# A change to a kernel

A Trainium2 kernel in Tile for eight cores. Each change is traced through the code before it is run; then its result is given, and at the end why.

## The reference

~~~python
import numpy as np
import jax
import jax.numpy as jnp
def _softmax(x, axis=-1):
    return jax.nn.softmax(x, axis=axis)
def _gelu(x):
    return jax.nn.gelu(x, approximate=True)
def _silu(x):
    return jax.nn.silu(x)
def _sigmoid(x):
    return jax.nn.sigmoid(x)
def _layernorm(x, axis=-1, eps=1e-05):
    m = jnp.mean(x, axis=axis, keepdims=True)
    v = jnp.var(x, axis=axis, keepdims=True)
    return (x - m) / jnp.sqrt(v + eps)
def _scatter_add(tgt, idx, src, axis=0):
    return tgt.at[idx].add(src)
def _segment_sum(src, seg, n):
    return jax.ops.segment_sum(src, seg, n)
kernel_name = 'mk_macaron_d1_jaxref_r4_bfeb35'
def setup_float32(seed: int=0):
    np.random.seed(seed)
    _w = jnp.asarray
    def _L0_attn_setup():
        import jax, jax.numpy as jnp
        import numpy as np
        B, S, D = (4, 1024, 256)
        H = 16
        HD = D // H
        def feature_map(x):
            return jnp.exp(-jnp.square(x) * 0.5)
        key = jax.random.key(0)
        ks = jax.random.split(key, 9)
        s = 1.0 / np.sqrt(D)
        return {'x': jax.random.normal(ks[0], (B, S, D), dtype=jnp.float32), 'Wq': jax.random.normal(ks[1], (D, D), dtype=jnp.float32) * s, 'bq': jax.random.normal(ks[2], (D,), dtype=jnp.float32) * s, 'Wk': jax.random.normal(ks[3], (D, D), dtype=jnp.float32) * s, 'bk': jax.random.normal(ks[4], (D,), dtype=jnp.float32) * s, 'Wv': jax.random.normal(ks[5], (D, D), dtype=jnp.float32) * s, 'bv': jax.random.normal(ks[6], (D,), dtype=jnp.float32) * s, 'Wo': jax.random.normal(ks[7], (D, D), dtype=jnp.float32) * s, 'bo': jax.random.normal(ks[8], (D,), dtype=jnp.float32) * s}
    _L0_attn_in = _L0_attn_setup()
    def _L0_ffn_setup():
        import jax, jax.numpy as jnp
        import numpy as np
        CAPACITY_FACTOR = 1.25
        key = jax.random.key(0)
        k1, k2, k3, k4 = jax.random.split(key, 4)
        B, T, D, F, E = (4, 1024, 256, 1024, 8)
        s = 0.02
        return {'x': jax.random.normal(k1, (B, T, D), dtype=jnp.float32), 'wg': jax.random.normal(k2, (D, E), dtype=jnp.float32) * s, 'W1': jax.random.normal(k3, (E, D, F), dtype=jnp.float32) * s, 'b1': jnp.zeros((E, F), dtype=jnp.float32), 'W2': jax.random.normal(k4, (E, F, D), dtype=jnp.float32) * s, 'b2': jnp.zeros((E, D), dtype=jnp.float32)}
    _L0_ffn_in = _L0_ffn_setup()
    _d = {'L0_attn_x': _L0_attn_in['x'], 'L0_attn_Wq': _L0_attn_in['Wq'], 'L0_attn_bq': _L0_attn_in['bq'], 'L0_attn_Wk': _L0_attn_in['Wk'], 'L0_attn_bk': _L0_attn_in['bk'], 'L0_attn_Wv': _L0_attn_in['Wv'], 'L0_attn_bv': _L0_attn_in['bv'], 'L0_attn_Wo': _L0_attn_in['Wo'], 'L0_attn_bo': _L0_attn_in['bo'], 'L0_ffn_wg': _L0_ffn_in['wg'], 'L0_ffn_W1': _L0_ffn_in['W1'], 'L0_ffn_b1': _L0_ffn_in['b1'], 'L0_ffn_W2': _L0_ffn_in['W2'], 'L0_ffn_b2': _L0_ffn_in['b2']}
    _x0 = _d['L0_attn_x']
    _d['L0_attn_x'] = jax.random.normal(jax.random.fold_in(jax.random.key(0), 1), (8, 512, 256), dtype=_x0.dtype)
    del _x0
    return _d
def reference_float32(L0_attn_x, L0_attn_Wq, L0_attn_bq, L0_attn_Wk, L0_attn_bk, L0_attn_Wv, L0_attn_bv, L0_attn_Wo, L0_attn_bo, L0_ffn_wg, L0_ffn_W1, L0_ffn_b1, L0_ffn_W2, L0_ffn_b2):
    def _L0_attn_ref(x, Wq, bq, Wk, bk, Wv, bv, Wo, bo):
        import jax, jax.numpy as jnp
        import numpy as np
        B, S, D = (4, 1024, 256)
        H = 16
        HD = D // H
        def feature_map(x):
            return jnp.exp(-jnp.square(x) * 0.5)
        b, s, _ = x.shape
        q = feature_map((x @ Wq + bq).reshape(b, s, H, HD))
        k = feature_map((x @ Wk + bk).reshape(b, s, H, HD))
        v = (x @ Wv + bv).reshape(b, s, H, HD)
        coeff = jnp.sum(q * k, axis=-1, keepdims=True)
        qkv = coeff * v
        out = qkv.reshape(b, s, H * HD)
        return out @ Wo + bo
    def _L0_ffn_ref(x, wg, W1, b1, W2, b2):
        import jax, jax.numpy as jnp
        import numpy as np
        CAPACITY_FACTOR = 1.25
        B, T, D = x.shape
        E = wg.shape[1]
        N = B * T
        capacity = int(N / E * CAPACITY_FACTOR) + 1
        xf = x.reshape(N, D)
        logits = xf @ wg
        scores = jax.nn.softmax(logits, axis=-1)
        top1 = jnp.argmax(scores, axis=-1)
        combine_w = jnp.take_along_axis(scores, top1[:, None], axis=1)[:, 0]
        oh = jax.nn.one_hot(top1, E, dtype=jnp.int32)
        rank = jnp.take_along_axis(jnp.cumsum(oh, axis=0), top1[:, None], axis=1)[:, 0] - 1
        valid = rank < capacity
        trash = E * capacity
        slot = jnp.where(valid, top1 * capacity + rank, trash)
        buf = jnp.zeros((E * capacity + 1, D), dtype=x.dtype).at[slot].set(xf)
        eb = buf[:E * capacity].reshape(E, capacity, D)
        h = jax.nn.gelu(jnp.einsum('ecd,edf->ecf', eb, W1) + b1[:, None, :], approximate=False)
        y = jnp.einsum('ecf,efd->ecd', h, W2) + b2[:, None, :]
        yf = y.reshape(E * capacity, D)
        gathered = yf[jnp.minimum(slot, E * capacity - 1)]
        out_flat = jnp.where(valid[:, None], gathered, 0.0) * combine_w[:, None]
        return out_flat.reshape(B, T, D)
    x = L0_attn_x
    x = x + 0.5 * _L0_ffn_ref(_layernorm(x, axis=-1), L0_ffn_wg, L0_ffn_W1, L0_ffn_b1, L0_ffn_W2, L0_ffn_b2)
    x = x + _L0_attn_ref(_layernorm(x, axis=-1), L0_attn_Wq, L0_attn_bq, L0_attn_Wk, L0_attn_bk, L0_attn_Wv, L0_attn_bv, L0_attn_Wo, L0_attn_bo)
    x = x + 0.5 * _L0_ffn_ref(_layernorm(x, axis=-1), L0_ffn_wg, L0_ffn_W1, L0_ffn_b1, L0_ffn_W2, L0_ffn_b2)
    return x
_drawn_inputs = setup_float32
def setup_float32(seed=0):
    import zlib
    import numpy as np
    out = dict(_drawn_inputs(seed))
    spreads = {'L0_ffn_b1': (0.0, 0.8), 'L0_ffn_b2': (0.0, 0.776)}
    factors = {'L0_attn_bq': 5.461,
     'L0_attn_bk': 5.699,
     'L0_attn_bo': 7.665,
     'L0_ffn_wg': 3.876,
     'L0_ffn_W1': 5.173,
     'L0_ffn_W2': 4.786}
    for name, (base, spread) in spreads.items():
        noise = np.random.default_rng([zlib.crc32(name.encode()), seed]).standard_normal(out[name].shape)
        drawn = base * np.exp(spread * noise) if base else spread * noise
        out[name] = jnp.asarray(drawn.astype(out[name].dtype))
    for name, factor in factors.items():
        out[name] = (out[name] * factor).astype(out[name].dtype)
    return out
def setup_inputs():
    return {k: jnp.asarray(v).astype(jnp.bfloat16) for k, v in setup_float32(0).items()}
def reference(**inputs):
    out = reference_float32(**{k: v.astype(jnp.float32) for k, v in inputs.items()})
    return jax.tree.map(lambda v: v.astype(jnp.bfloat16), out)
~~~

## The kernel

This version passes the check below. Parts that the changes do not touch are left out, as marked.

~~~python
from concourse import bass, mybir
from concourse.replica_groups import get_dma_mask_from_physical, logical_to_physical_core_id
from concourse.libnrt import PhysicalAddress
F32 = mybir.dt.float32
BF = mybir.dt.bfloat16
FP = mybir.dt.float16
I32 = mybir.dt.int32
ACT = mybir.ActivationFunctionType
ALU = mybir.AluOpType
AX = mybir.AxisListType
ENG = mybir.EngineType
E, D, F, T, NT, CAP = 8, 256, 1024, 512, 4, 641
W = 512
NB = 3
WF = 160
# ... lines 16 to 19 left out
def kernel(tc, ins, outs):
    nc = tc.nc
    x = ins["L0_attn_x"]
    out = outs[0]
    PE, SC, V, G = nc.tensor, nc.scalar, nc.vector, nc.gpsimd
    with (
        tc.sbuf_pool(name="const", bufs=1) as cp,
        tc.sbuf_pool(name="wk", bufs=1) as wk,
        tc.sbuf_pool(name="hp", bufs=2) as hp,
        tc.psum_pool(name="ps", bufs=1) as pp,
        tc.manual_schedule(engines={ENG.PE, ENG.Activation, ENG.DVE, ENG.Pool}),
    ):
        def bank(shape, dt, name):
            return pp.tile(shape, dt, name=name, tag="b", bufs=8)
        def fbank(name):
            return bank([128, W], F32, name)
        pidv = nc.sync.partition_id()
        x_sb = wk.tile([128, NT, D], BF, name="x_sb")
        xin = x[0].rearrange("(t p) d -> p t d", p=128)
        nc.sync.dma_start(out=x_sb[:, 0:2, :], in_=xin[:, 0:2, :])
        SC.dma_start(out=x_sb[:, 2:4, :], in_=xin[:, 2:4, :])
        wg_sb = cp.tile([128, 2, E], BF, name="wg_sb")
        SC.dma_start(out=wg_sb[:], in_=ins["L0_ffn_wg"].rearrange("(p k) e -> p k e", k=2))
        rows = cp.tile([64, 128], BF, name="rows")
# ... lines 44 to 51 stand in the diff
        def load_w1(e):
            src = ins["L0_ffn_W1"][e].rearrange("(p k) f -> p k f", k=2)
            for k in range(2):
                nc.sync.dma_start(out=w1_sb[e][:, k, :], in_=src[:, k, :])
        def load_w2(e):
            src = ins["L0_ffn_W2"][e].rearrange("(f p) d -> p f d", p=128)
            for k in range(2):
                nc.sync.dma_start(out=w2_sb[e][:, 4 * k : 4 * k + 4, :], in_=src[:, 4 * k : 4 * k + 4, :])
        load_w1(0)
        for e in range(E):
            if e + 1 < E:
                load_w1(e + 1)
            load_w2(e)
# ... lines 65 to 87 stand in the diff
        cmat = cp.tile([128, 2, D + 2], BF, name="cmat")
        for k in range(2):
            G.affine_select(out=cmat[:, k, 0:D], in_=cm0[:], pattern=[[1, D]], compare_op=ALU.not_equal,
                            fill=1.0 - 1.0 / D, base=-k, channel_multiplier=-2)
        G.memset(cmat[:, :, D : D + 2], 1.0 / D)
        iota = cp.tile([128, E, W], FP, name="iota")
# ... lines 94 to 103 stand in the diff
        pid = G.partition_id()
        sreg = {"pe": [PE.shape_register(i) for i in range(32)],
                "act": [SC.shape_register(i) for i in range(32)],
                "dve": [V.shape_register(i) for i in range(32)]}
        def bc(ap, shape):
            return ap.to_broadcast(shape)
        def rsqrt(dst, var, scale):
# ... lines 111 to 117 stand in the diff
            eq = wk.tile(SH, F32, name=f"eq{L}")
            V.tensor_tensor(out=eq[:], in0=lg, in1=bc(mx[:], SH), op=ALU.is_ge)
            V.tensor_tensor(out=eq[:], in0=eq[:], in1=bc(desc[:], SH), op=ALU.mult)
            m2 = wk.tile([128, NT, 1], F32, name=f"m2{L}")
            V.tensor_reduce(out=m2[:, :, 0], in_=eq[:], axis=AX.X, op=ALU.max)
            oh = wk.tile(SH, FP, name=f"oh{L}")
            V.tensor_tensor(out=oh[:], in0=bc(desc[:], SH), in1=bc(m2[:], SH), op=ALU.is_equal)
            step = wk.tile(SH, FP, name=f"step{L}")
            V.tensor_tensor(out=step[:], in0=bc(desc[:], SH), in1=bc(m2[:], SH), op=ALU.is_lt)
# ... lines 127 to 141 stand in the diff
            ob = wk.tile([128, NT], F32, name=f"ob{L}")
            V.tensor_reduce(out=ob[:], in_=obase[:], axis=AX.X, op=ALU.add)
            lc = wk.tile(SH, F32, name=f"lc{L}")
            V.tensor_tensor(out=lc[:], in0=lg, in1=bc(mx[:], SH), op=ALU.subtract)
            cnt = wk.tile([1, E], I32, name=f"cnt{L}")
            V.tensor_scalar(out=cnt[:], in0=pr[0:1, 0, :], scalar1=1.0, scalar2=None, op0=ALU.max)
            ohs = wk.tile(SH, F32, name=f"ohs{L}")
            V.tensor_tensor(out=ohs[:], in0=pr[:, 1 : 1 + NT, :], in1=oh[:], op=ALU.mult)
            xw = wk.tile([1, 1], I32, name=f"xw{L}")
            V.tensor_reduce(out=xw[:], in_=pr[0:1, 0, :], axis=AX.X, op=ALU.max)
            rk = wk.tile([128, NT], F32, name=f"rk{L}")
            V.tensor_reduce(out=rk[:], in_=ohs[:], axis=AX.X, op=ALU.add)
# ... lines 154 to 161 stand in the diff
            return R
        def load_counts(R, eng):
            _, vals = nc.values_load_multi_w_load_instructions(
                R["cnt"][:], engines=[eng], min_val=1, max_val=T,
                skip_runtime_bounds_check_because="a count of 512 one-hot rows, raised to at least 1")
            return vals
        def shapes(R, eng, nm):
            vals = load_counts(R, {"pe": ENG.PE, "act": ENG.Activation, "dve": ENG.DVE}[nm])
            for h in range(2):
                g = range(4 * h, 4 * h + 4)
# ... lines 172 to 184 stand in the diff
        def onehot_rest(R, P, scale):
            _, (nmax,) = nc.values_load_multi_w_load_instructions(
                R["xw"][:], engines=[ENG.Pool], min_val=0, max_val=T,
                skip_runtime_bounds_check_because="the largest count of 512 one-hot rows")
            R["nmax"] = nmax
            for lo, hi in ((WF, WG), (WG, W)):
                with tc.If(nmax > lo):
                    G.iota(iota[:, :, lo:hi], pattern=[[W, E], [1, hi - lo]], base=lo - 2048, channel_multiplier=0,
                           allow_small_or_imprecise_dtypes=True)
                    for t in range(NT):
                        kw = dict(scalar2=scale[:, t : t + 1], op1=ALU.mult) if scale is not None else dict(scalar2=None)
                        G.tensor_scalar(out=P[t][:, :, lo:hi], in0=iota[:, :, lo:hi],
                                        scalar1=R["slot"][:, t : t + 1], op0=ALU.is_equal, **kw)
        def counts(R, L):
            oh, ts = R["oh"], R["ts"]
# ... lines 200 to 203 left out
            with tc.collective(replica_groups=GROUP, shared_outs=[allc[:]], sems=1) as cc:
                (recv,) = cc.sems
                inc = cc.remote_dma_broadcast_einops(allc[:], ts[:, 0, :], remote_sem=recv,
# ... lines 207 to 209 left out
        def capacity(R, L):
            mc = wk.tile([128, 8, E], F32, name=f"mc{L}")
            G.tensor_tensor(out=mc[:], in0=R["allc"][:], in1=bc(mask8[:], [128, 8, E]), op=ALU.mult)
            for n in (4, 2, 1):
                G.tensor_tensor(out=mc[:, 0:n, :], in0=mc[:, 0:n, :], in1=mc[:, n : 2 * n, :], op=ALU.add)
            sc2 = wk.tile(SH, F32, name=f"sc2{L}")
            G.tensor_tensor(out=sc2[:], in0=R["oh"][:], in1=bc(mc[:, 0:1, :], SH), op=ALU.mult)
            for n in (4, 2, 1):
                G.tensor_tensor(out=sc2[:, :, 0:n], in0=sc2[:, :, 0:n], in1=sc2[:, :, n : 2 * n], op=ALU.add)
            gr = wk.tile([128, NT], F32, name=f"gr{L}")
            G.tensor_tensor(out=gr[:], in0=sc2[:, :, 0], in1=R["rk"][:], op=ALU.add)
            G.tensor_scalar(out=gr[:], in0=gr[:], scalar1=float(CAP), scalar2=0.5, op0=ALU.is_lt, op1=ALU.mult)
            cw = wk.tile([128, NT, 1], FP, name=f"cw{L}")
            G.tensor_tensor(out=cw[:, :, 0], in0=R["sm"][:], in1=gr[:], op=ALU.mult)
            R["cw"] = cw
        def softmax_sum(R, L):
            sc1 = wk.tile(SH, F32, name=f"sc1{L}")
            V.tensor_tensor(out=sc1[:], in0=R["oh"][:], in1=bc(R["ts"][:, 1:2, :], SH), op=ALU.mult)
            cr = wk.tile([128, NT], F32, name=f"cr{L}")
            V.tensor_reduce(out=cr[:], in_=sc1[:], axis=AX.X, op=ALU.add)
            comp = wk.tile([128, NT, 1], FP, name=f"comp{L}")
            V.tensor_tensor(out=comp[:, :, 0], in0=cr[:], in1=R["rk"][:], op=ALU.add)
            R["comp"] = comp
            sm = wk.tile([128, NT], F32, name=f"sm{L}")
            V.tensor_reduce(out=sm[:], in_=R["ex"][:], axis=AX.X, op=ALU.add)
            V.reciprocal(out=sm[:], in_=sm[:])
            R["sm"] = sm
        def row_of(col, name):
            pc = fbank("p" + name)
            for t in range(NT):
                PE.matmul(pc[:, t * 128 : (t + 1) * 128], lhsT=col[:, t, :].to_broadcast([128, 128]), rhs=idf[:],
                          start=True, stop=True, skip_group_check=True)
            r = wk.tile([128, T], FP, name=name, tag=name[:-1])
            SC.copy(out=r[:], in_=pc[:])
            return r
# ... lines 245 to 259 stand in the diff
            hook = lambda *key: hooks.get(key, lambda: None)()
            def gather_mm(e):
                for k in range(2):
                    psx[e, k] = fbank(f"psx{L}_{e}_{k}")
                    for t in range(NT):
                        PE.matmul(psx[e, k][:].shape_from_register(spe[e]), lhsT=xl(t, k),
                                  rhs=P[t][:, e, :].shape_from_register(spe[e]), start=(t == 0), stop=(t == NT - 1))
            def gather_ev(e):
                xg[e] = hp.tile([128, 2, W], BF, name=f"xg{L}_{e}", tag="xg", bufs=3)
# ... lines 269 to 271 left out
            def up(e, pr_):
                if e not in h:
                    h[e] = hp.tile([128, 8, W], BF, name=f"h{L}_{e}", tag="h")
                    h[e, 1] = hp.tile([128, NB, W], FP, name=f"hb{L}_{e}", tag="hb")
                for f in (2 * pr_, 2 * pr_ + 1):
                    ps = fbank(f"psh{L}_{e}_{f}")
                    for k in range(2):
                        PE.matmul(ps[:].shape_from_register(spe[e]), lhsT=w1_sb[e][:, k, f * 128 : (f + 1) * 128],
                                  rhs=xg[e][:, k, :].shape_from_register(spe[e]), start=(k == 0), stop=(k == 1))
                    if f < NB:
                        V.tensor_scalar(out=h[e, 1][:, f, :].shape_from_register(sdv[e]),
                                        in0=ps[:].shape_from_register(sdv[e]), scalar1=b1c(e, f), scalar2=None,
                                        op0=ALU.add)
                    else:
                        SC.activation(out=h[e][:, f, :].shape_from_register(sac[e]),
                                      in_=ps[:].shape_from_register(sac[e]), func=ACT.Gelu, bias=b1c(e, f))
            def up_last(e):
                SC.activation(out=h[e][:, 0:NB, :].shape_from_register(sac4[e]),
                              in_=h[e, 1][:].shape_from_register(sac4[e]), func=ACT.Gelu)
            def down(e, f):
                if f == FO[0]:
                    psy[e] = [fbank(f"psy{L}_{e}_{k}") for k in range(2)]
                for k in range(2):
                    PE.matmul(psy[e][k][:].shape_from_register(spe[e]), lhsT=w2_sb[e][:, f, k::2],
                              rhs=h[e][:, f, :].shape_from_register(spe[e]), start=(f == FO[0]), stop=(f == FO[-1]))
            def down_ev(e):
                for k in range(2):
                    if e == E - 1 and k == 1:
                        SC.activation(out=ysta[:, e, k, :].shape_from_register(sac[e]),
                                      in_=psy[e][k][:].shape_from_register(sac[e]), func=ACT.Identity, bias=b2c(e, k))
                    else:
                        V.tensor_scalar(out=ysta[:, e, k, :].shape_from_register(sdv[e]),
                                        in0=psy[e][k][:].shape_from_register(sdv[e]), scalar1=b2c(e, k), scalar2=None,
                                        op0=ALU.add)
                if e < E - 1:
                    G.tensor_copy(out=yc[:, :, bass.ds(R["start"][e], WF)], in_=ysta[:, e, :, 0:WF])
                if e == E - 2:
                    with tc.If(R["nmax"] > WF):
                        for u in range(E - 1):
                            G.tensor_copy(out=yc[:, :, bass.ds(R["start"][u], W)], in_=ysta[:, u, :, :])
                if e == E - 1:
                    for k in range(2):
# ... lines 314 to 328 stand in the diff
            for e in range(E):
                for i, p in enumerate(PO):
                    if e + 1 < E:
                        up(e + 1, p)
                    down(e, FO[2 * i])
                    down(e, FO[2 * i + 1])
                if e + 1 < E:
                    up_last(e + 1)
                if e + 3 < E:
                    gather_mm(e + 3)
                hook(e, "d")
                down_ev(e)
                if e + 3 < E:
                    gather_ev(e + 3)
                hook(e)
        xT = wk.tile([128, 2, T], BF, name="xT")
        pst = [bank([128, T], BF, f"pst{k}") for k in range(2)]
        for k in range(2):
            for t in range(NT):
                PE.transpose(out=pst[k][:, t * 128 : (t + 1) * 128], in_=x_sb[:, t, k::2], identity=idb[:])
        V.tensor_copy(out=xT[:, 0, :], in_=pst[0][:])
# ... lines 350 to 356 stand in the diff
                PE.matmul(psl[:, NT + 1 + k2, :], lhsT=cmat[:, k, k2:D:2], rhs=wg_sb[:, k, :], start=(k == 0),
                          stop=(k == 1), skip_group_check=True)
        for t in range(NT):
            for k in range(2):
                PE.matmul(psl[:, t, :], lhsT=xT[:, k, t * 128 : (t + 1) * 128], rhs=wg_sb[:, k, :],
                          start=(k == 0), stop=(k == 1), skip_group_check=True)
        st1 = wk.tile([128, NT, 6], F32, name="st1")
        mv1 = wk.tile([128, NT, 2], F32, name="mv1")
        for t in range(NT):
            V.bn_stats(out=st1[:, t, :], in_=x_sb[:, t, :])
        for t in range(NT):
            V.bn_aggr(out=mv1[:, t, :], in_=st1[:, t, :])
        wgs = cp.tile([128, 1, E], F32, name="wgs")
        V.tensor_copy(out=wgs[:, 0, :], in_=psl[:, NT, :])
        lg1 = wk.tile(SH, F32, name="lg1")
        V.tensor_tensor(out=lg1[:], in0=bc(mv1[:, :, 0:1], SH), in1=bc(wgs[:], SH), op=ALU.mult)
        V.tensor_tensor(out=lg1[:], in0=psl[:, 0:NT, :], in1=lg1[:], op=ALU.subtract)
# ... lines 374 to 388 stand in the diff
        for k in range(2):
            PE.transpose(out=psb[:, 64 + 8 * k : 72 + 8 * k], in_=rows2[:, k::2], identity=idb[0:8, 0:8])
        cols = cp.tile([128, 80], F32, name="cols")
# ... lines 392 to 412 stand in the diff
        HT = T // 2
        hs = [slice(0, HT), slice(HT, T)]
        accc = []
        def residual1():
            for i in range(2):
                a = bank([128, 2, HT], F32, f"accc{i}")
                for k2 in range(2):
                    for k in range(2):
# ... lines 421 to 429 stand in the diff
            psc = bank([128, D + 2], F32, f"psc{c}")
            for k in range(2):
                PE.matmul(psc[:], lhsT=yc[:, k, c * 128 : (c + 1) * 128], rhs=cmat[:, k, :], start=(k == 0),
                          stop=(k == 1), skip_group_check=True)
            eng = V.tensor_copy if c % 2 == 0 else SC.copy
            eng(out=ysc[:, c, :], in_=psc[:])
        sq = [hp.tile([128, 2, HT], BF, name=f"sqx{i}", tag="sq") for i in range(2)]
        rb = [hp.tile([128, 1, HT], F32, name=f"rb{i}", tag="rb") for i in range(2)]
        xn2 = [hp.tile([128, 2, HT], FP, name=f"xn2{i}", tag="xn2") for i in range(2)]
        s4 = [hp.tile([128, 4, HT], FP, name=f"s4{i}", tag="s4") for i in range(2)]
# ... lines 440 to 479 stand in the diff
        def a_co(i):
            pco[i] = bank([128, 2, HT], F32, f"pco{i}")
            for m in range(2):
# ... lines 483 to 495 stand in the diff
        junk = wk.tile([128, NT, D], BF, name="junk")
        def ln3(i):
            if i == 0:
                psl2[0] = bank([128, NT, E], F32, "psl2")
            for t in (2 * i, 2 * i + 1):
                for k in range(2):
                    PE.matmul(psl2[0][:, t, :], lhsT=x3b[:, k, t * 128 : (t + 1) * 128], rhs=wgc[:, k, :],
                              start=(k == 0), stop=(k == 1), skip_group_check=True)
            for t in (2 * i, 2 * i + 1):
                pcs[t] = bank([128, D], F32, f"pcs{t}")
                for k in range(2):
                    PE.matmul(pcs[t][:], lhsT=x3b[:, k, t * 128 : (t + 1) * 128], rhs=cmat[:, k, 0:D],
                              start=(k == 0), stop=(k == 1), skip_group_check=True)
        def ln3_sq(i):
            for t in (2 * i, 2 * i + 1):
                SC.activation(out=junk[:, t, :], in_=pcs[t][:], func=ACT.Square, accum_out=ssq[:, t : t + 1])
        def ln3_ev(i):
# ... lines 513 to 535 stand in the diff
                PE.matmul(pmean[:, t : t + 1], lhsT=R1["PT"][:, c, t * 128 : (t + 1) * 128], rhs=ysc[:, c, D : D + 1],
# ... lines 537 to 565 stand in the diff
                a = bank([128, D], F32, f"po{t}")
                for k in range(2):
# ... lines 568 to 576 stand in the diff
            for k in range(2):
                PE.transpose(out=pt[:, k, :], in_=yc[:, k, c * 128 : (c + 1) * 128], identity=idb[:])
            eng = V.tensor_copy if c % 2 == 0 else SC.copy
            eng(out=ys[:, c, :].rearrange("p (a k) -> p k a", k=2), in_=pt[:])
        fin = [wk.tile([128, D], BF, name=f"fin{t}") for t in range(NT)]
        every = [wk.tile([128, E, W], BF, name=f"every{t}", tag=f"P{t}") for t in range(NT)]
        for t in range(NT):
            for c in range(NT):
                PE.matmul(po[t][:], lhsT=R2["PT"][:, c, t * 128 : (t + 1) * 128], rhs=ys[:, c, :], start=False,
                          stop=(c == NT - 1), skip_group_check=True)
            if t % 2 == 0:
                V.tensor_scalar(out=fin[t][:], in0=po[t][:], scalar1=mean2[:, t, :], scalar2=None, op0=ALU.add)
            else:
                SC.activation(out=fin[t][:], in_=po[t][:], func=ACT.Identity, bias=mean2[:, t, :])
        with tc.collective(replica_groups=GROUP, shared_outs=[v[:, :, 0:D] for v in every], sems=NT) as cc:
            for arm in tc.SwitchCoreId([ENG.Pool], n=128):
                r = arm.logical % 8
                first = arm.logical - r
                phys = [logical_to_physical_core_id(first + i, arm.node_id_4) for i in range(8)]
                dst = PhysicalAddress.from_phys(phys[0])
                masks = [get_dma_mask_from_physical(p, phys[0]) for p in phys]
                for t in range(NT):
                    cc.remote_dma(every[t][:, r, 0:D], fin[t][:], remote_sem=cc.sems[t], pid=dst.pnc,
                                  routing_id=dst.rid, dma_engine_mask=masks[r])
                if r == 0:
                    for t in range(NT):
                        cc.wait_inc(cc.sems[t], sum(bin(m).count("1") for m in masks), acquire=[every[t][:, :, 0:D]])
# ... lines 604 to 607 left out
~~~

## The check

Each version is built for the chip and then run in the instruction-level simulator with its race detector on. The run must end, and the outputs must be finite and agree with the reference within bounds. A version can fail by a data race, a semaphore race, a deadlock, NaN or inf, wrong values, a read of memory that it has not written, or a refusal by the build. The simulator fills memory that was never written with NaN and refuses most reads of bytes that still belong to an earlier tile. Tile gives a tile its slot at its first write; tiles of one tag take their slots in the order in which the code first writes them, while other ready work may be reordered; a deadlock over slots is found when the kernel is built.

## Change 1, to the kernel above

~~~diff
--- before.py
+++ after.py
@@ -44,8 +44,11 @@
         SC.dma_start(out=rows[:], in_=ins["L0_ffn_b1"].rearrange("e (f p) -> (e f) p", p=128))
         rows2 = cp.tile([8, D], BF, name="rows2")
         SC.dma_start(out=rows2[:], in_=ins["L0_ffn_b2"][:, :])
-        rows3 = cp.tile([6, 128], BF, name="rows3")
-        rows4 = cp.tile([1, D], BF, name="rows4")
+        ones2 = cp.tile([128, D], FP, name="ones2")
+        V.memset(ones2[:], 1.0)
+        ones = ones2[:, 0:128]
+        brow = cp.tile([128, 4, D], BF, name="brow")
+        V.memset(brow[:].rearrange("p a b -> p (a b)").bitcast(F32), 0.0)
         w1_sb = [cp.tile([128, 2, F], BF, name=f"w1_{e}") for e in range(E)]
         w2_sb = [cp.tile([128, 8, D], BF, name=f"w2_{e}") for e in range(E)]
         wa = {n: cp.tile([128, 2, D], BF, name="wa_" + n) for n in "qkvo"}
@@ -65,23 +68,20 @@
         for n in "qkv":
             nc.sync.dma_start(out=wa[n][:], in_=ins["L0_attn_W" + n].rearrange("(p k) f -> p k f", k=2))
         nc.sync.dma_start(out=wa["o"][:], in_=ins["L0_attn_Wo"].rearrange("(k p) f -> p k f", p=128))
-        for i, n in enumerate(("q", "k", "v")):
-            nc.sync.dma_start(out=rows3[2 * i : 2 * i + 2, :], in_=ins["L0_attn_b" + n].rearrange("(k p) -> k p", p=128))
-        nc.sync.dma_start(out=rows4[:], in_=ins["L0_attn_bo"].rearrange("(o d) -> o d", o=1))
+        for i, n in enumerate("qkvo"):
+            nc.sync.dma_start(out=brow[0:1, i, :], in_=ins["L0_attn_b" + n].rearrange("(o d) -> o d", o=1))
         SC.preload_act_table_set("natural_log_exp_and_others")
-        ones = cp.tile([128, 128], FP, name="ones")
-        V.memset(ones[:], 1.0)
         cm0 = cp.tile([128, D], BF, name="cm0")
         V.memset(cm0[:], -1.0 / D)
         eps = cp.tile([128, 1], F32, name="eps")
         V.memset(eps[:], 1e-5)
         idf = cp.tile([128, 128], FP, name="idf")
-        G.affine_select(out=idf[:], in_=ones[:], pattern=[[-1, 128]], compare_op=ALU.is_equal,
+        G.affine_select(out=idf[:], in_=ones, pattern=[[-1, 128]], compare_op=ALU.is_equal,
                         fill=0.0, base=0, channel_multiplier=1)
         desc = cp.tile([128, 1, E], F32, name="desc")
         G.iota(desc[:, 0, :], pattern=[[-1, E]], base=E, channel_multiplier=0, allow_small_or_imprecise_dtypes=True)
         tri = cp.tile([128, 128], FP, name="tri")
-        G.affine_select(out=tri[:], in_=ones[:], pattern=[[1, 128]], compare_op=ALU.is_gt,
+        G.affine_select(out=tri[:], in_=ones, pattern=[[1, 128]], compare_op=ALU.is_gt,
                         fill=0.0, base=0, channel_multiplier=-1)
         base_f = cp.tile([128, 1, E], F32, name="base_f")
         G.iota(base_f[:, 0, :], pattern=[[W, E]], base=-2048, channel_multiplier=0, allow_small_or_imprecise_dtypes=True)
@@ -94,10 +94,10 @@
         G.iota(iota[:, :, 0:WF], pattern=[[W, E], [1, WF]], base=-2048, channel_multiplier=0,
                allow_small_or_imprecise_dtypes=True)
         tri8 = cp.tile([128, 8, 8], F32, name="tri8")
-        G.affine_select(out=tri8[:], in_=ones[:, 0:64].rearrange("p (a b) -> p a b", b=8),
+        G.affine_select(out=tri8[:], in_=ones2[:, 0:64].rearrange("p (a b) -> p a b", b=8),
                         pattern=[[1, 8], [-1, 8]], compare_op=ALU.is_gt, fill=0.0, base=0, channel_multiplier=0)
         ysta = wk.tile([128, E, 2, W], BF, name="ysta")
-        G.memset(ysta[:, :, :, 0:WF].bitcast(F32), 0.0)
+        G.memset(ysta[:].bitcast(F32), 0.0)
         idb = cp.tile([128, 128], BF, name="idb")
         V.tensor_copy(out=idb[:], in_=idf[:])
         yc = wk.tile([128, 2, 2 * W], BF, name="yc")
@@ -111,7 +111,7 @@
             SC.activation(out=dst, in_=var, func=ACT.Ln, bias=eps[:], scale=scale)
             SC.activation(out=dst, in_=dst, func=ACT.Exp, scale=-0.5)
         SH = [128, NT, E]
-        def route(lg, L):
+        def route(lg, rstd, L):
             R = {}
             mx = wk.tile([128, NT, 1], F32, name=f"mx{L}")
             V.tensor_reduce(out=mx[:, :, 0], in_=lg, axis=AX.X, op=ALU.max)
@@ -127,15 +127,15 @@
             pr = bank([128, 1 + NT, E], F32, f"pr{L}")
             pst_ = bank([128, 1, E], F32, f"pstep{L}")
             for t in range(NT):
-                PE.matmul(pr[:, 0, :], lhsT=ones[:], rhs=oh[:, t, :], start=(t == 0), stop=(t == NT - 1),
+                PE.matmul(pr[:, 0, :], lhsT=ones, rhs=oh[:, t, :], start=(t == 0), stop=(t == NT - 1),
                           skip_group_check=True)
             for t in range(NT):
                 o = pr[:, 1 + t, :]
                 for u in range(t):
-                    PE.matmul(o, lhsT=ones[:], rhs=oh[:, u, :], start=(u == 0), stop=False, skip_group_check=True)
+                    PE.matmul(o, lhsT=ones, rhs=oh[:, u, :], start=(u == 0), stop=False, skip_group_check=True)
                 PE.matmul(o, lhsT=tri[:], rhs=oh[:, t, :], start=(t == 0), stop=True, skip_group_check=True)
             for t in range(NT):
-                PE.matmul(pst_[:, 0, :], lhsT=ones[:], rhs=step[:, t, :], start=(t == 0), stop=(t == NT - 1),
+                PE.matmul(pst_[:, 0, :], lhsT=ones, rhs=step[:, t, :], start=(t == 0), stop=(t == NT - 1),
                           skip_group_check=True)
             obase = wk.tile(SH, F32, name=f"obase{L}")
             V.tensor_tensor(out=obase[:], in0=oh[:], in1=bc(base_f[:], SH), op=ALU.mult)
@@ -154,8 +154,9 @@
             slot = wk.tile([128, NT], F32, name=f"slot{L}")
             sti = wk.tile([1, E], I32, name=f"sti{L}")
             ts = wk.tile([128, 2, E], F32, name=f"ts{L}")
+            V.tensor_tensor(out=lc[:], in0=lc[:], in1=bc(rstd[:].unsqueeze(2), SH), op=ALU.mult)
+            V.tensor_tensor(out=slot[:], in0=rk[:], in1=ob[:], op=ALU.add)
             V.tensor_copy(out=ts[:, 0, :], in_=pr[:, 0, :])
-            V.tensor_tensor(out=slot[:], in0=rk[:], in1=ob[:], op=ALU.add)
             V.tensor_copy(out=sti[:], in_=pst_[0:1, 0, :])
             V.tensor_copy(out=ts[:, 1, :], in_=pst_[:, 0, :])
             R.update(oh=oh, slot=slot, rk=rk, lg=lg, mx=mx, lc=lc, cnt=cnt, xw=xw, sti=sti, ts=ts)
@@ -172,13 +173,12 @@
                 eng.move_shape([sreg[nm][i] for i in g], [[(1, vals[i])] for i in g])
                 if nm == "act":
                     eng.move_shape([sreg[nm][8 + i] for i in g], [[(1, vals[i]), (W, NB)] for i in g])
-        def softmax_terms(R, rstd, L):
-            V.tensor_tensor(out=R["lc"][:], in0=R["lc"][:], in1=bc(rstd[:].unsqueeze(2), SH), op=ALU.mult)
+        def softmax_terms(R, L):
             R["ex"] = wk.tile(SH, F32, name=f"ex{L}")
             SC.activation(out=R["ex"][:], in_=R["lc"][:], func=ACT.Exp)
             SC.preload_act_table(ACT.Gelu)
-        def onehot(R, P, scale, es):
-            for t in range(NT):
+        def onehot(R, P, scale, es, ts=range(NT)):
+            for t in ts:
                 kw = dict(scalar2=scale[:, t : t + 1], op1=ALU.mult) if scale is not None else dict(scalar2=None)
                 V.tensor_scalar(out=P[t][:, es, 0:WF], in0=iota[:, es, 0:WF],
                                 scalar1=R["slot"][:, t : t + 1], op0=ALU.is_equal, **kw)
@@ -245,15 +245,16 @@
         def comp_rows(R, L):
             cb = row_of(R["comp"], f"compb{L}")
             R["PT"] = wk.tile([128, NT, T], FP, name=f"PT{L}", tag="PT")
+            eng = V if L == 1 else G
             for c in range(NT):
-                G.tensor_scalar(out=R["PT"][:, c, :], in0=cb[:], scalar1=pcol[:, c : c + 1], scalar2=None,
+                eng.tensor_scalar(out=R["PT"][:, c, :], in0=cb[:], scalar1=pcol[:, c : c + 1], scalar2=None,
                                 op0=ALU.is_equal)
         def cw_rows(R, L):
             R["cwb"] = row_of(R["cw"], f"cwb{L}")
         def weigh(R, cs):
             for c in cs:
                 V.tensor_tensor(out=R["PT"][:, c, :], in0=R["PT"][:, c, :], in1=R["cwb"][:], op=ALU.mult)
-        def experts(R, P, xl, L, hooks):
+        def experts(R, P, scale, xl, L, hooks):
             spe, sdv = sreg["pe"], sreg["dve"]
             sac, sac4 = sreg["act"][0:8], sreg["act"][8:16]
             xg, h, psx, psy = {}, {}, {}, {}
@@ -314,15 +315,21 @@
                         V.tensor_copy(out=yc[:, k, bass.ds(R["last"], W)], in_=ysta[:, e, k, :])
             FO = [4, 5, 3, 6, 7, 0, 1, 2]
             PO = [0, 2, 1, 3]
+            onehot(R, P, scale, slice(0, 2))
+            shapes(R, V, "dve")
             gather_mm(0)
+            gather_mm(1)
+            onehot(R, P, scale, slice(2, 5), (0, 1))
             gather_ev(0)
-            gather_mm(1)
             gather_ev(1)
+            hook("first")
+            onehot(R, P, scale, slice(2, 5), (2, 3))
             for p in PO:
                 up(0, p)
             up_last(0)
             gather_mm(2)
             gather_ev(2)
+            onehot(R, P, scale, slice(5, 8))
             _, (R["last"],) = nc.values_load_multi_w_load_instructions(
                 R["sti"][:, E - 1 : E], engines=[ENG.DVE], min_val=0, max_val=T,
                 skip_runtime_bounds_check_because="a prefix sum of one-hot counts over 512 rows")
@@ -350,7 +357,7 @@
         SC.copy(out=xT[:, 1, :], in_=pst[1][:])
         psl = bank([128, 2 * NT, E], F32, "psl1")
         for k in range(2):
-            PE.matmul(psl[:, NT, :], lhsT=ones[:], rhs=wg_sb[:, k, :], start=(k == 0), stop=(k == 1),
+            PE.matmul(psl[:, NT, :], lhsT=ones, rhs=wg_sb[:, k, :], start=(k == 0), stop=(k == 1),
                       skip_group_check=True)
         for k2 in range(2):
             for k in range(2):
@@ -374,15 +381,16 @@
         wgc = cp.tile([128, 2, E], FP, name="wgc")
         rstd1 = wk.tile([128, NT], F32, name="rstd1")
         rsqrt(rstd1[:], mv1[:, :, 1], 1.0)
-        R1 = route(lg1[:], 1)
-        shapes(R1, PE, "pe")
+        nb1 = wk.tile([128, NT], F32, name="nb1")
+        V.scalar_tensor_tensor(out=nb1[:], in0=mv1[:, :, 0], scalar=-1.0, in1=rstd1[:], op0=ALU.mult, op1=ALU.mult)
         xn1 = wk.tile([128, NT, D], FP, name="xn1")
         for t in range(NT):
-            G.tensor_scalar(out=xn1[:, t, :], in0=x_sb[:, t, :], scalar1=mv1[:, t, 0:1],
-                            scalar2=rstd1[:, t : t + 1], op0=ALU.subtract, op1=ALU.mult)
+            SC.activation(out=xn1[:, t, :], in_=x_sb[:, t, :], func=ACT.Identity, scale=rstd1[:, t : t + 1],
+                          bias=nb1[:, t : t + 1])
+        R1 = route(lg1[:], rstd1, 1)
+        shapes(R1, PE, "pe")
         P1 = [wk.tile([128, E, W], BF, name=f"P1_{t}", tag=f"P{t}") for t in range(NT)]
-        onehot(R1, P1, None, slice(0, 2))
-        softmax_terms(R1, rstd1, 1)
+        softmax_terms(R1, 1)
         shapes(R1, SC, "act")
         psb = bank([128, 80], BF, "psb")
         PE.transpose(out=psb[:, 0:64], in_=rows[:], identity=idb[0:64, 0:64])
@@ -392,21 +400,15 @@
         V.tensor_copy(out=cols[:], in_=psb[:])
         b1c = lambda e, f: cols[:, 8 * e + f : 8 * e + f + 1]
         b2c = lambda e, k: cols[:, 64 + 8 * k + e : 65 + 8 * k + e]
-        onehot(R1, P1, None, slice(2, 8))
-        V.tensor_copy(out=wgc[:], in_=psl[:, NT + 1 : NT + 3, :])
-        softmax_sum(R1, 1)
-        shapes(R1, V, "dve")
         onehot_rest(R1, P1, None)
         mask8 = cp.tile([128, 8, 1], F32, name="mask8")
         G.tensor_copy(out=mask8[:], in_=tri8[:, bass.ds(pid, 1), :].rearrange("p a b -> p b a"))
         pcol = cp.tile([128, NT], F32, name="pcol")
         G.iota(pcol[:], pattern=[[128, NT]], base=0, channel_multiplier=1, allow_small_or_imprecise_dtypes=True)
         counts(R1, 1)
-        capacity(R1, 1)
-        G.memset(ysta[:, :, :, WF:W].bitcast(F32), 0.0)
         bd1 = cp.tile([128, 8, 16], FP, name="bd1")
         bdo = cp.tile([128, 8, 16], FP, name="bdo")
-        G.affine_select(out=bd1[:], in_=ones[:].rearrange("p (a b) -> p a b", b=16), pattern=[[-16, 8], [0, 16]],
+        G.affine_select(out=bd1[:], in_=ones.rearrange("p (a b) -> p a b", b=16), pattern=[[-16, 8], [0, 16]],
                         compare_op=ALU.is_ge, fill=0.0, base=0, channel_multiplier=1)
         G.affine_select(out=bdo[:], in_=bd1[:], pattern=[[16, 8], [0, 16]],
                         compare_op=ALU.is_ge, fill=0.0, base=15, channel_multiplier=-1)
@@ -421,9 +423,11 @@
                         PE.matmul(a[:, k2, :], lhsT=cmat[:, k, k2:D:2], rhs=xT[:, k, hs[i]],
                                   start=(k == 0 and k2 == 0), stop=False, skip_group_check=True)
                 accc.append(a)
-        experts(R1, P1, lambda t, k: xn1[:, t, k::2], 1,
-                {(1,): lambda: comp_rows(R1, 1), (5,): lambda: cw_rows(R1, 1),
-                 (6,): lambda: (weigh(R1, [0, 1]), residual1()), (7, "d"): lambda: weigh(R1, [2, 3])})
+        experts(R1, P1, None, lambda t, k: xn1[:, t, k::2], 1,
+                {("first",): lambda: (softmax_sum(R1, 1), capacity(R1, 1),
+                                      V.tensor_copy(out=wgc[:], in_=psl[:, NT + 1 : NT + 3, :])),
+                 (1,): lambda: comp_rows(R1, 1), (4,): lambda: cw_rows(R1, 1),
+                 (5,): lambda: weigh(R1, [0, 1]), (6,): lambda: (weigh(R1, [2, 3]), residual1())})
         SC.preload_act_table_set("natural_log_exp_and_others")
         ysc = wk.tile([128, NT, D + 2], BF, name="ysc")
         for c in range(NT):
@@ -440,40 +444,36 @@
         vb = [hp.tile([128, 2, HT], BF, name=f"vb{i}", tag="vb") for i in range(2)]
         eqk = [hp.tile([128, 2, HT], FP, name=f"eqk{i}", tag="eqk") for i in range(2)]
         qv = [hp.tile([128, 2, HT], BF, name=f"qv{i}", tag="qv") for i in range(2)]
-        pqk, pvc, pco, pvar = {}, {}, {}, {}
+        pq, pco, pvar = {}, {}, {}
         x3b = wk.tile([128, 2, T], BF, name="x3b")
-        cols2 = cp.tile([128, 10], F32, name="cols2")
-        bac = lambda i, m: cols2[:, 2 * i + m : 2 * i + m + 1]
-        boc = lambda k: cols2[:, 6 + 2 * k : 7 + 2 * k]
-        def a_accc(i):
-            for k in range(2):
+        def a_accc(i, ks=(0, 1)):
+            for k in ks:
                 for c in range(NT):
                     PE.matmul(accc[i][:, k, :], lhsT=ysc[:, c, k:D:2], rhs=R1["PT"][:, c, hs[i]], start=False,
                               stop=(c == NT - 1), skip_group_check=True)
+        def a_sq(i):
             SC.activation(out=sq[i][:], in_=accc[i][:], func=ACT.Square)
         def a_var(i):
             pvar[i] = bank([128, HT], F32, f"pvar{i}")
             for k in range(2):
-                PE.matmul(pvar[i][:], lhsT=ones[:], rhs=sq[i][:, k, :], start=(k == 0), stop=(k == 1))
+                PE.matmul(pvar[i][:], lhsT=ones, rhs=sq[i][:, k, :], start=(k == 0), stop=(k == 1))
             rsqrt(rb[i][:, 0, :], pvar[i][:], 1.0 / D)
             V.tensor_tensor(out=xn2[i][:], in0=accc[i][:], in1=bc(rb[i][:], [128, 2, HT]), op=ALU.mult)
-        def a_qk(i):
-            for j, n in enumerate("qk"):
-                ps = bank([128, 2, HT], F32, f"p{n}{i}")
+        def a_bias(i):
+            for j in range(3):
+                pq[i, j] = bank([128, 2, HT], F32, f"pqkv{j}{i}")
                 for m in range(2):
-                    for k in range(2):
-                        PE.matmul(ps[:, m, :], lhsT=wa[n][:, k, m * 128 : (m + 1) * 128],
-                                  rhs=xn2[i][:, k, :], start=(k == 0), stop=(k == 1), skip_group_check=True)
-                for m in range(2):
-                    SC.activation(out=s4[i][:, 2 * j + m, :], in_=ps[:, m, :], func=ACT.Square, bias=bac(j, m))
+                    PE.matmul(pq[i, j][:, m, :], lhsT=brow[:, j, m * 128 : (m + 1) * 128], rhs=ones2[:],
+                              start=(m == 0), stop=False, skip_group_check=True)
+        def a_proj(i, j):
+            for m in range(2):
+                for k in range(2):
+                    PE.matmul(pq[i, j][:, m, :], lhsT=wa["qkv"[j]][:, k, m * 128 : (m + 1) * 128],
+                              rhs=xn2[i][:, k, :], start=False, stop=(k == 1), skip_group_check=True)
+            if j < 2:
+                SC.activation(out=s4[i][:, 2 * j : 2 * j + 2, :], in_=pq[i, j][:], func=ACT.Square)
         def a_v(i):
-            pvc[i] = bank([128, 2, HT], F32, f"pvc{i}")
-            for m in range(2):
-                for k in range(2):
-                    PE.matmul(pvc[i][:, m, :], lhsT=wa["v"][:, k, m * 128 : (m + 1) * 128], rhs=xn2[i][:, k, :],
-                              start=(k == 0), stop=(k == 1), skip_group_check=True)
-            for m in range(2):
-                V.tensor_scalar(out=vb[i][:, m, :], in0=pvc[i][:, m, :], scalar1=bac(2, m), scalar2=None, op0=ALU.add)
+            V.tensor_copy(out=vb[i][:], in_=pq[i, 2][:])
         def a_exp(i):
             V.tensor_tensor(out=s4[i][:, 0:2, :], in0=s4[i][:, 0:2, :], in1=s4[i][:, 2:4, :], op=ALU.add)
             SC.activation(out=eqk[i][:], in_=s4[i][:, 0:2, :], func=ACT.Exp, scale=-0.5)
@@ -483,13 +483,16 @@
                 PE.matmul(pco[i][:, m, :], lhsT=bdo[:].rearrange("p a b -> p (a b)"), rhs=eqk[i][:, m, :],
                           start=True, stop=True, skip_group_check=True)
             V.tensor_tensor(out=qv[i][:], in0=pco[i][:], in1=vb[i][:], op=ALU.mult)
+        def a_bo(i):
+            for k in range(2):
+                PE.matmul(accc[i][:, k, :], lhsT=brow[:, 3, k::2], rhs=ones2[:], start=False, stop=False,
+                          skip_group_check=True)
         def a_wo(i):
             for k in range(2):
                 for m in range(2):
                     PE.matmul(accc[i][:, k, :], lhsT=wa["o"][:, m, k::2], rhs=qv[i][:, m, :], start=False,
                               stop=(m == 1), skip_group_check=True)
-            V.tensor_scalar(out=x3b[:, 0, hs[i]], in0=accc[i][:, 0, :], scalar1=boc(0), scalar2=None, op0=ALU.add)
-            SC.activation(out=x3b[:, 1, hs[i]], in_=accc[i][:, 1, :], func=ACT.Identity, bias=boc(1))
+            (V.tensor_copy if i == 0 else SC.copy)(out=x3b[:, :, hs[i]], in_=accc[i][:])
         psl2 = {}
         pcs = {}
         ssq = wk.tile([128, NT], F32, name="ssq")
@@ -513,23 +516,28 @@
             for t in (2 * i, 2 * i + 1):
                 SC.copy(out=x3c[:, t, :], in_=pcs[t][:])
         a_accc(0)
-        a_accc(1)
+        a_sq(0)
+        a_accc(1, [0])
         a_var(0)
-        psb2 = bank([128, 10], BF, "psb2")
-        PE.transpose(out=psb2[:, 0:6], in_=rows3[:], identity=idb[0:6, 0:6])
-        for k in range(2):
-            PE.transpose(out=psb2[:, 6 + 2 * k : 7 + 2 * k], in_=rows4[:, k::2], identity=idb[0:1, 0:1])
-        V.tensor_copy(out=cols2[:, 0:7], in_=psb2[:, 0:7])
-        V.tensor_copy(out=cols2[:, 8:9], in_=psb2[:, 8:9])
+        a_accc(1, [1])
+        a_sq(1)
+        a_bias(0)
         a_var(1)
-        a_qk(0)
+        a_proj(0, 0)
+        a_proj(0, 1)
+        a_proj(0, 2)
+        a_exp(0)
         a_v(0)
-        a_exp(0)
-        a_qk(1)
+        a_bo(0)
+        a_bias(1)
+        a_proj(1, 0)
+        a_proj(1, 1)
         a_co(0)
+        a_exp(1)
+        a_proj(1, 2)
         a_v(1)
-        a_exp(1)
         a_wo(0)
+        a_bo(1)
         pmean = bank([128, NT], F32, "pmean")
         for t in range(NT):
             for c in range(NT):
@@ -537,29 +545,23 @@
                           start=(c == 0), stop=(c == NT - 1), skip_group_check=True)
         mean2 = wk.tile([128, NT, 1], F32, name="mean2")
         a_co(1)
+        a_wo(1)
         ln3(0)
         ln3_sq(0)
-        a_wo(1)
         x3c = wk.tile([128, NT, D], BF, name="x3c")
         ln3(1)
         rstd3 = wk.tile([128, NT], F32, name="rstd3")
-        R2 = route(psl2[0][:], 2)
         ln3_sq(1)
         rsqrt(rstd3[:], ssq[:], 1.0 / D)
+        R2 = route(psl2[0][:], rstd3, 2)
         ln3_ev(0)
         ln3_ev(1)
+        softmax_terms(R2, 2)
         shapes(R2, PE, "pe")
+        shapes(R2, SC, "act")
         P2 = [wk.tile([128, E, W], BF, name=f"P2_{t}", tag=f"P{t}") for t in range(NT)]
-        onehot(R2, P2, rstd3, slice(0, 2))
-        softmax_terms(R2, rstd3, 2)
-        shapes(R2, SC, "act")
-        onehot(R2, P2, rstd3, slice(2, 8))
-        softmax_sum(R2, 2)
-        V.tensor_tensor(out=mean2[:, :, 0], in0=pmean[:], in1=mv1[:, :, 0], op=ALU.add)
-        shapes(R2, V, "dve")
         onehot_rest(R2, P2, rstd3)
         counts(R2, 2)
-        capacity(R2, 2)
         po = []
         def residual2():
             for t in range(NT):
@@ -568,9 +570,12 @@
                     PE.matmul(a[:, k::2], lhsT=x3b[:, k, t * 128 : (t + 1) * 128], rhs=idb[:], start=(k == 0), stop=False,
                               skip_group_check=True)
                 po.append(a)
-        experts(R2, P2, lambda t, k: x3c[:, t, k::2], 2,
-                {(1,): lambda: comp_rows(R2, 2), (5,): lambda: cw_rows(R2, 2),
-                 (6,): lambda: (weigh(R2, [0, 1]), residual2()), (7, "d"): lambda: weigh(R2, [2, 3])})
+        experts(R2, P2, rstd3, lambda t, k: x3c[:, t, k::2], 2,
+                {("first",): lambda: (softmax_sum(R2, 2), capacity(R2, 2)),
+                 (0,): lambda: (comp_rows(R2, 2), V.tensor_tensor(out=mean2[:, :, 0], in0=pmean[:], in1=mv1[:, :, 0],
+                                                                  op=ALU.add)),
+                 (2,): lambda: cw_rows(R2, 2), (4,): lambda: weigh(R2, [0]), (5,): lambda: weigh(R2, [1]),
+                 (6,): lambda: (weigh(R2, [2, 3]), residual2())})
         ys = wk.tile([128, NT, D], BF, name="ys")
         for c in range(NT):
             pt = bank([128, 2, 128], BF, f"pt{c}")
~~~

### Trace

**Step 1. Inventory, in diff order.**
- Constants: `rows3`, `rows4` and the later `cols2` give way to `ones2` [128,256] FP, `ones` as its slice, and `brow` [128,4,256] BF, zeroed and then filled on partition 0 by four DMAs.
- `ysta` is zeroed whole by one Pool memset; the later `WF:W` memset goes.
- `route` takes `rstd` and scales `lc`; `softmax_terms` loses that line.
- `onehot` gains `ts`; `comp_rows` uses V for L=1 and G for L=2.
- `experts` now holds `onehot`, `shapes(R, V, "dve")`, both first gathers and `hook("first")`.
- `xn1` moves from Pool to ScalarE, with a new `nb1`.
- `softmax_sum`, `capacity` and the `wgc` copy move into hooks; `weigh`, `cw_rows` and `mean2` move.
- The attention biases become matmuls into `pq` (tag "b") and `accc`.
- `route(…, 2)` moves below `rsqrt(rstd3…)`; `pmean` lives longer.

**Step 2. Does `brow` carry the biases with no unwritten byte?** `V.memset(brow…bitcast(F32), 0.0)` covers 1024 bf16 = 512 fp32 words on all 128 partitions. The DMAs write `brow[0:1, i, :]` later in the program, a tracked overwrite. `lhsT=brow[:, j, m*128:(m+1)*128]` is 128×128 and `rhs=ones2[:]` is 128×256, so each output is the single nonzero row: b[m*128+p]. The q/k/v projections use the same slice of `wa`. For `o`, `brow[:, 3, k::2]` matches `wa["o"][:, m, k::2]`. A bf16/fp16 operand pair already occurs in `lhsT=ones` with `rhs=wg_sb`.

**Step 3. Do the accumulate bits work in `pq`?** The tile [128,2,256] F32 is 2048 bytes, one bank. m=0 has `start=True`; the Trainium skill's PSUM page says this clears the bits of the whole bank over the quadrants written, here all four. m=1 has `start=False`, meets clear bits on columns 256..511, and overwrites. `a_proj` runs four matmuls with `start=False` and adds. No later start lands in that bank before `SC.activation(… in_=pq[i, j][:], func=ACT.Square)`. For `accc`, the bits are already set by `residual1`, so `a_bo` adds; `xn2[i]` was formed from `accc[i]` earlier in program order and `a_proj(i, …)` on PE needs `xn2[i]`, so the bias cannot enter the norm.

**Step 4. Names removed.** `bac`, `boc`, `pqk`, `pvc`, `psb2` have no remaining printed user: `a_v` copies `pq[i, 2]`, and `a_wo` copies `accc[i]` to `x3b[:, :, hs[i]]`. `s4[:, 2j:2j+2]` covers the four blocks for j=0,1. Values match the old sums.

**Step 5. `xn1`.** `nb1 = (mean * -1) * rstd`; Identity gives x·rstd − mean·rstd. Scale and bias are [128,1] pointers, which ScalarE takes. `nb1` is written on V before the ACT reads. Identity is filler in every table set.

**Step 6. One-hot coverage.** Experts 0,1 for all t precede `gather_mm(0)`, `gather_mm(1)`. Experts 2..4 get t=0,1 and then t=2,3 before `gather_mm(2)`. Experts 5..7 are written after `gather_ev(2)`; at e=0 the loop gathers 3, at e=2 it gathers 5, at e=4 it gathers 7. All are written in time. The DVE shape registers are loaded before `gather_ev(0)` and `up(0, p)` on the same engine.

**Step 7. Could `onehot_rest` coming first harm `P`?** Its writes `P[t][:, :, lo:hi]` stand in `tc.If(nmax > lo)` and are now the first in program order. Where the branch is skipped, no count passes `lo`, and the gather's shape register stops at the count, so unwritten columns are not read. P2 reuses the slot of P1: is V's `0:WF` write ordered after PE's reads of P1? V reaches it only after `route` reads `psl2`, written by PE long after expert 7's gather. Closed by `lg=psl2[0][:]`. How the builder treats a slot claimed inside an If is not printed; no fault shows from the lines.

**Step 8. Hooks.** `softmax_sum` writes `R["sm"]` and `comp` before `capacity` reads `sm`, in tuple order. `comp_rows` at (1,) or (0,) follows; `cw_rows` at (4,) or (2,) follows `capacity`. `weigh` at 5,6 (L=1) and 4,5,6 (L=2) follows both, and all four c are weighed before `a_accc` or the final matmuls. `wgc` is written in "first" of L=1 and read in `ln3`. `mask8` and `pcol` precede `experts`. The wait for `allc` lies in the omitted lines.

**Step 9. Can the eight banks deadlock?** L=1 start: `psl` until "first", plus four `psx`: 5. V frees `psl` without needing PE to pass an allocation beyond the four `psx`. Attention: accc0, accc1, pvar0, pq×3, pvar1 make 7. `a_bias(1)` takes three more once pvar0 and pvar1 go: 2+3+3 = 8; those releases come from ACT's Ln, fed by matmuls already issued. `a_co(0)` needs `eqk[0]` anyway, which needs the squares that free pq 0,0 and 0,1. Before experts 2: pmean, psl2, pcs×4, pr2, pstep2 = 8, and ACT's `ln3_ev` frees pcs with no PE help. Then pmean plus four psx; at e=0 pmean, two psy, two psx and `pc` make 6, leaving two for psh. V reaches the `mean2` read after `down_ev(0)` and `gather_ev(3)`, both fed by earlier PE work. No cycle.

**Step 10. Is there SBUF room?** The sum is near the limit, so bytes per partition, each tile padded to 32.
- const: w1 32768 + w2 32768 + wa 4096 + iota 8192 + brow 2048 + cmat 1056 + the rest about 3900 = about 84830.
- wk: P 32768, ysta 16384, yc 4096, PT 4096, ten tensors of about 2048, compb and cwb 2048, small tiles about 4450, two routes included, with `allc` taken as 256 each = about 82300.
- hp: xg 6144, h 16384, hb 6144, six tags of 2048, s4 4096 = 45056.

Total about 212190 against 224−16 = about 208 KiB, or about 212,800. Growth is about 1500 bytes. It fits, by about 600 bytes, unless an unseen line or builder constant takes more.

**Step 11. Other neighbours.** PT's L=2 writer on Pool reads `cb` and `pcol`, both SBUF, legal there; its slot waits for `pmean`'s matmuls, issued long before. `ysta`'s full memset precedes every `down_ev`. The Exp in `softmax_terms(R2, 2)` follows `rsqrt` and precedes the Gelu preload, so table sets stay in order.

**Step 12. Weighing.** No certain fault appears. The riskiest new access is the `start=False` write of m=1 in `a_bias`, closed by `start=(m == 0)` clearing the whole bank. What remains is the thin SBUF margin and the first write of `P` inside an If. The forecast is that the version passes.

Verdict before the run: it passes the check (chance of passing: 72 in 100).

### Result

The version passed the check.

## Why change 1 passed

A near version gave wrong values:

~~~text
AssertionError: relative error 1.378493e-01 > 2e-2
assert 0.13784932796039817 < 0.02
~~~

From that version to this one:

~~~diff
--- before.py
+++ after.py
@@ -45,5 +45,9 @@
         rows2 = cp.tile([8, D], BF, name="rows2")
         SC.dma_start(out=rows2[:], in_=ins["L0_ffn_b2"][:, :])
+        ones2 = cp.tile([128, D], FP, name="ones2")
+        V.memset(ones2[:], 1.0)
+        ones = ones2[:, 0:128]
         brow = cp.tile([128, 4, D], BF, name="brow")
+        V.memset(brow[:].rearrange("p a b -> p (a b)").bitcast(F32), 0.0)
         w1_sb = [cp.tile([128, 2, F], BF, name=f"w1_{e}") for e in range(E)]
         w2_sb = [cp.tile([128, 8, D], BF, name=f"w2_{e}") for e in range(E)]
@@ -68,8 +72,4 @@
             nc.sync.dma_start(out=brow[0:1, i, :], in_=ins["L0_attn_b" + n].rearrange("(o d) -> o d", o=1))
         SC.preload_act_table_set("natural_log_exp_and_others")
-        ones2 = cp.tile([128, D], FP, name="ones2")
-        V.memset(ones2[:], 1.0)
-        ones = ones2[:, 0:128]
-        V.memset(brow[:].rearrange("p a b -> p (a b)").bitcast(F32), 0.0)
         cm0 = cp.tile([128, D], BF, name="cm0")
         V.memset(cm0[:], -1.0 / D)
~~~

The passing version could most easily have broken at `brow`, which has two writers. `V.memset(brow[:].rearrange("p a b -> p (a b)").bitcast(F32), 0.0)` clears all 128 partitions, partition 0 among them. The four DMAs `nc.sync.dma_start(out=brow[0:1, i, :], ...)` then put the q, k, v and o biases on partition 0. Tile keeps overlapping writes in the order in which the code writes them, so the text order decides which bytes survive. Here the memset stands right after `brow = cp.tile(...)`, before the DMAs, and the biases stay.

The near version had the same memset after the DMA loop. There the memset is the later write, so it waits for the DMAs and then zeroes partition 0, biases included. All four attention biases become 0.0. Every byte is written and every access ordered, so no NaN, race or unwritten read appears; only the comparison fails, `relative error 1.378493e-01 > 2e-2`. The other lines that moved, `ones2`, its memset and `ones`, write only constants and would not change a value; that split was not run. The rule comes from the code's order and Tile's write-after-write tracking. No Trainium skill page is needed.

On a chip. No chip run of this version is shown, and a pass in the simulator leaves that open.

The trace in hindsight. Step 2 decided it: "The DMAs write `brow[0:1, i, :]` later in the program, a tracked overwrite" is exactly what the near version reverses.

Step 10 is false in one count, "ten tensors of about 2048". There are nine: `x_sb`, `xT`, `xn1`, `ysc`, `x3b`, `junk`, `x3c`, `ys`, `fin`. Its total of about 82300 fits nine; ten would give about 84300.

Step 12 ranked the `start=False` write as the riskiest access, while the place that broke nearby was the order of the `brow` writes.

Step 8 rests on left-out lines for `allc`, and step 10 guesses its size. The pass settles the doubts about SBUF space and the first write of `P` inside an If, as far as the build and the simulator go.

To carry over. When a change clears a whole tile and fills part of it by DMA, check that the clear stands before the fill in the code. Tile preserves that order, so a clear written later erases the data without any race or NaN.
